# A change to a kernel

A Trainium2 kernel in raw Bass. Each change is traced through the code before it is run; then its result is given, and at the end why.

## The inputs

From the reference program:

~~~python
kernel_name = 'mk_decoder_postln_d1_seqx_r4_3c8a14'
~~~

The reference program's inputs, by name, type and shape:

~~~text
x: float32 [16, 128, 256]
ctx_1024: float32 [16, 128, 256]
L0_attn_wq: float32 [16, 256, 16]
L0_attn_bq: float32 [16, 1, 16]
L0_attn_wk: float32 [16, 256, 16]
L0_attn_bk: float32 [16, 1, 16]
L0_attn_wv: float32 [16, 256, 16]
L0_attn_bv: float32 [16, 1, 16]
L0_attn_wo: float32 [256, 256]
L0_attn_bo: float32 [256]
L0_xattn_w: float32 [256]
L0_xattn_u: float32 [256]
L0_ffn_Wg: float32 [8, 256]
L0_ffn_W1: float32 [8, 256, 1024]
L0_ffn_b1: float32 [8, 1024]
L0_ffn_W2: float32 [8, 1024, 256]
L0_ffn_b2: float32 [8, 256]
~~~

## The kernel

This version passes the check below. Parts that the changes do not touch are left out, as marked.

~~~python
from contextlib import ExitStack
import concourse.bass as bass
from concourse import mybir
F32 = mybir.dt.float32
F32R = mybir.dt.float32r
F16 = mybir.dt.float16
BF16 = mybir.dt.bfloat16
ALU = mybir.AluOpType
ACT = mybir.ActivationFunctionType
AX_X = mybir.AxisListType.X
P = 128
EPS = 1e-5
def decoder_layer(nc, x, ctx_in, wq, wk, wv, wo, cols, bv, bo, wg, w1, b1, w2, b2, out):
    B, S, D = x.shape
    E, _, F = w1.shape
    H = 16
    DH = D // H
    C = D // P
    HC = H // C
    HQ = HC // 2
    FC = F // P
    G = FC // 2
    PAIR = 2
    NPAIR = B // PAIR
    TOK = PAIR * S
    BOTH = 2 * TOK
    VW = DH + 1
    QUADS = PAIR * C * 2
    UNITS = PAIR * C
    SLOTS = 2 * G
    RING = 4
    PW = C * F // G
    assert S == P and C == 2 and DH == 16 and BOTH == 512 and NPAIR * PAIR == B
    assert SLOTS * E > ROUTE_STEP[-1] and E % 2 == 0
    with ExitStack() as ctx:
        def sb(name, shape, dt=F32):
            return ctx.enter_context(nc.sbuf_tensor(name, shape, dt))
        def sem(name):
            return ctx.enter_context(nc.semaphore(name))
        ident = sb("ident", [P, P])
        head_mask = sb("head_mask", [P, HC])
# ... lines 42 to 45 left out
        bqk = sb("bqk", [P, 2, C])
# ... lines 47 to 67 left out
        q_hi = sb("q_hi", [P, C, PAIR * S], F32R)
        q_lo = sb("q_lo", [P, C, PAIR * S], F32R)
        k_both = sb("k_both", [P, 2, C, PAIR * S])
        k_hi = sb("k_hi", [P, C, PAIR * S], F32R)
        kd = sb("kd", [P, 2, PAIR, HC, S], F32R)
# ... lines 73 to 76 left out
        neg_max = sb("neg_max", [P, QUADS, HQ])
        probs = sb("probs", [P, 2, 2, HQ, S])
# ... lines 79 to 115 left out
        h_hi = sb("h_hi", [P, G, BOTH], F32R)
        h_lo = sb("h_lo", [P, G, BOTH], F32R)
# ... lines 118 to 127 left out
        up_ps = [ctx.enter_context(nc.psum_tensor(f"up_ps{i}", [P, BOTH], F32)) for i in range(2)]
        down_ps = [ctx.enter_context(nc.psum_tensor(f"down_ps{i}", [P, 512], F32)) for i in range(2)]
        bank = [ctx.enter_context(nc.psum_tensor(f"bank{i}", [P, 512], F32)) for i in range(4)]
        def group(w, g):
            return w.rearrange("p (c f) -> p c f", c=C)[:, :, g * F // G:(g + 1) * F // G]
        def by_chunk(t):
            return t[:].rearrange("p (c n) -> p c n", c=C)
        def by_head(t):
            return t[:].rearrange("p (h t) -> p h t", h=HQ)
        def by_tile(t):
            return t[:].rearrange("p (j d) -> p j d", j=PAIR)
        def by_cjt(t):
            return t[:].rearrange("p (c j t) -> p c j t", c=C, j=PAIR)
        consts_loaded = sem("consts_loaded")
        masks_made = sem("masks_made")
        proj_loaded = sem("proj_loaded")
        proj_hi_ready = sem("proj_hi_ready")
# ... lines 145 to 152 left out
        xt_ready = sem("xt_ready")
        q_ps = sem("q_ps")
        k_ps = sem("k_ps")
        v_ps = sem("v_ps")
        q_hi_ready = sem("q_hi_ready")
        q_ready = sem("q_ready")
        k_hi_ready = sem("k_hi_ready")
        k_rest_ready = sem("k_rest_ready")
        kd_ready = sem("kd_ready")
        v_step = sem("v_step")
        scores_ps = sem("scores_ps")
        max_ready = sem("max_ready")
        shifted = sem("shifted")
        probs_ready = sem("probs_ready")
        pt_ps = sem("pt_ps")
        pt_hi_ready = sem("pt_hi_ready")
        pt_ready = sem("pt_ready")
        pv_ps = sem("pv_ps")
        inv_ready = sem("inv_ready")
        att_ready = sem("att_ready")
        att_t_ps = sem("att_t_ps")
        att_hi_ready = sem("att_hi_ready")
# ... lines 175 to 222 left out
        up_done = sem("up_done")
        gelu_done = sem("gelu_done")
        h_hi_ready = sem("h_hi_ready")
        h_ready = sem("h_ready")
        down_done = sem("down_done")
        added = sem("added")
        CONSTS = 8
        def first(p):
            return isinstance(p, int) and p == 0
        block = ctx.enter_context(nc.Block())
        @block.sync
        def _(sp):
            def load_pair(p):
                sp.wait_ge(xt_ps, p)
                sp.wait_ge(x_bo_ready, p)
                sp.dma_start(x_in[:], x[bass.ds(PAIR * p, PAIR)].rearrange("j s d -> s j d")).then_inc(x_loaded, 16)
                sp.wait_ge(ctx_t_ps, p)
                sp.dma_start(ctx_sb[:], ctx_in[bass.ds(PAIR * p, PAIR)].rearrange("j s d -> s j d")).then_inc(ctx_loaded, 16)
            def load_w1(e, n, parity, reused=True):
                if reused:
                    sp.wait_ge(w1_ready, G * (n - 1))
                w = w1[e] if isinstance(e, int) else w1[bass.ds(e, 1)].rearrange("a r f -> (a r) f")
                sp.dma_start(w1_raw[:, parity].rearrange("p (c f) -> p c f", c=C), w.rearrange("(c p) f -> p c f", p=P))\
                    .then_inc(w1_loaded[parity], 16)
            def load_w2(e, n, parity, reused=True):
                if reused:
                    sp.wait_ge(w2_ready, G * (n - 1))
                w = w2[e] if isinstance(e, int) else w2[bass.ds(e, 1)].rearrange("a r d -> (a r) d")
                sp.dma_start(w2_raw[:, parity].rearrange("p (c d) -> p c d", c=FC), w.rearrange("(c p) d -> p c d", p=P))\
                    .then_inc(w2_loaded[parity], 16)
            def store(b):
                sp.wait_ge(out_ready, b + 1)
                sp.dma_start(out[bass.ds(PAIR * b, PAIR)].rearrange("j s d -> s j d"), acc[:]).then_inc(stored, 16)
                sp.wait_ge(stored, 16 * (b + 1))
                sp.sem_inc(acc_free, 1)
            sp.sem_inc(acc_free, 1)
            sp.dma_start(x_in[:], x[0:PAIR].rearrange("j s d -> s j d")).then_inc(x_loaded, 16)
            for i, w in enumerate((wq, wk, wv, wo)):
                sp.dma_start(projections[:, i], w.rearrange("(c p) d -> p c d", p=P)).then_inc(proj_loaded, 16)
            sp.dma_start(bqk[:], cols[:, 0:2, :]).then_inc(consts_loaded, 16)
            sp.dma_start(wu[:], cols[:, 2:4, :]).then_inc(consts_loaded, 16)
            sp.dma_start(bv_all[:], bv.rearrange("(a d) -> a d", a=1).to_broadcast([P, D])).then_inc(consts_loaded, 16)
            sp.dma_start(bo_all[:], bo.rearrange("(a d) -> a d", a=1).to_broadcast([P, D])).then_inc(consts_loaded, 16)
            for c in range(C):
                sp.dma_start(wg_raw[:, c, :], wg[c]).then_inc(consts_loaded, 16)
            sp.dma_start(b1_all[:], b1).then_inc(consts_loaded, 16)
            sp.dma_start(b2_raw[:], b2).then_inc(consts_loaded, 16)
            sp.dma_start(ctx_sb[:], ctx_in[0:PAIR].rearrange("j s d -> s j d")).then_inc(ctx_loaded, 16)
            load_w1(0, 0, 0, reused=False)
            load_w2(0, 0, 0, reused=False)
            load_w1(1, 1, 1, reused=False)
            sp.wait_ge(proj_ready, 4)
            load_w2(1, 1, 1, reused=False)
            load_pair(1)
            def load_weights(b):
                for e in range(E):
                    load_w1((e + 2) % E, b * E + (e + 2), e % 2)
                    load_w2((e + 2) % E, b * E + (e + 2), e % 2)
            with sp.Fori(0, NPAIR - 2) as b:
                load_weights(b)
                load_pair(b + 2)
                store(b)
            load_weights(NPAIR - 2)
            store(NPAIR - 2)
            with sp.Fori(0, E // 2 - 1) as k:
                for j in range(2):
                    load_w1(k * 2 + (j + 2), k * 2 + ((NPAIR - 1) * E + j + 2), j)
                    load_w2(k * 2 + (j + 2), k * 2 + ((NPAIR - 1) * E + j + 2), j)
            store(NPAIR - 1)
        @block.tensor
        def _(pe):
            def product(ps, hi, lo, rhs_hi, rhs_lo, first=True, last=True):
                nc.tensor.matmul(ps, hi, rhs_hi, start=first, stop=False)
                nc.tensor.matmul(ps, hi, rhs_lo, start=False, stop=False)
                return nc.tensor.matmul(ps, lo, rhs_hi, start=False, stop=last)
            def project(ps, which, c):
                for kc in range(C):
                    cols = slice(c * P, (c + 1) * P)
                    mm = product(ps, proj_hi[:, which, kc, cols], proj_lo[:, which, kc, cols],
                                 xt_hi[:, kc, :], xt_lo[:, kc, :], kc == 0, kc == C - 1)
                return mm
            def project_rows(ps, which, j):
                for kc in range(C):
                    rows = slice(j * S, (j + 1) * S)
                    mm = product(ps, xt_hi[:, kc, rows], xt_lo[:, kc, rows],
                                 proj_hi[:, which, kc, :], proj_lo[:, which, kc, :], kc == 0, kc == C - 1)
                return mm
            def turn(dst, src):
                for c in range(C):
                    for j in range(PAIR):
                        mm = nc.tensor.transpose(dst[:, c, j * S:(j + 1) * S], src[:, j, c * P:(c + 1) * P], ident[:])
                return mm
            def scores(p, u):
                c, j = divmod(u, PAIR)
                if j == 0:
                    pe.wait_ge(kd_ready, C * p + (c + 1))
                rows = slice(j * S, (j + 1) * S)
                if u == 2:
                    pe.wait_ge(att_ready, UNITS * p + 2)
                for i in range(2):
                    if u % 2:
                        pe.wait_ge(shifted, QUADS * p + (2 * u - 1 + i))
                    heads = slice(i * HQ, (i + 1) * HQ)
                    product(by_head(bank[i]), q_hi[:, c, rows], q_lo[:, c, rows],
                            kd[:, 0, j, heads, :], kd[:, 1, j, heads, :]).then_inc(scores_ps, 1)
            def turn_probs(p, u):
                if u == 0 and not first(p):
                    pe.wait_ge(x2_ready, p)
                for i in range(2):
                    g = 2 * u + i
                    pe.wait_ge(probs_ready, QUADS * p + (g + 1))
                    for h in range(HQ):
                        mm = nc.tensor.transpose(by_head(bank[2 + i])[:, h, :], probs[:, u % 2, i, h, :], ident[:])
                    mm.then_inc(pt_ps, 1)
            def weigh_values(p, u):
                c, j = divmod(u, PAIR)
                if u == 0:
                    pe.wait_ge(v_step, 5 * (p + 1))
                if u % 2 == 0:
                    pe.wait_ge(shifted, QUADS * p + (2 * u + 4))
                for i in range(2):
                    pe.wait_ge(pt_ready, QUADS * p + (2 * u + i + 1))
                    for h in range(HQ):
                        slot = i * HQ + h
                        ps = bank[u % 2][:, slot * VW:(slot + 1) * VW]
                        head = c * HC + i * HQ + h
                        hi, lo = pt_hi[:, i, h, :], pt_lo[:, i, h, :]
                        nc.tensor.matmul(ps, hi, v_hi[:, j, head, :], start=True, stop=False)
                        nc.tensor.matmul(ps, hi, v_mid[:, j, head, :], start=False, stop=False)
                        nc.tensor.matmul(ps, hi, v_lo[:, j, head, :], start=False, stop=False)
# ... lines 353 to 355 left out
            def attend(p, s):
                if s == X_STEP:
                    pe.wait_ge(x_loaded, 16 * (p + 1))
                    turn(by_chunk(bank[0]), x_in).then_inc(xt_ps, 1)
                if s == QK_STEP:
                    if first(p):
                        pe.wait_ge(proj_ready, 2)
                    else:
                        pe.wait_ge(ctx_t_ready, p)
                    pe.wait_ge(xt_ready, p + 1)
                    project(by_chunk(bank[1])[:, 0, :], 0, 0)
                    project(by_chunk(bank[1])[:, 1, :], 0, 1).then_inc(q_ps, 1)
                    project(by_chunk(bank[2])[:, 0, :], 1, 0)
                    project(by_chunk(bank[2])[:, 1, :], 1, 1).then_inc(k_ps, 1)
                if s == V_STEP:
                    if first(p):
                        pe.wait_ge(proj_ready, 4)
                    else:
                        pe.wait_ge(x2_biased, p)
                    project_rows(by_tile(bank[3])[:, 0, :], 2, 0)
                    project_rows(by_tile(bank[3])[:, 1, :], 2, 1).then_inc(v_ps, 1)
                if s == SCORE_STEP[0]:
                    pe.wait_ge(q_ready, p + 1)
                    if not first(p):
                        pe.wait_ge(exps_ready, p)
                for u in range(UNITS):
                    if s == SCORE_STEP[u]:
                        scores(p, u)
                    if s == TURN_STEP[u]:
                        turn_probs(p, u)
                    if s == VALUE_STEP[u]:
                        weigh_values(p, u)
                if s == ATT_STEP:
                    pe.wait_ge(att_ready, UNITS * (p + 1))
                    turn(by_chunk(bank[2]), att).then_inc(att_t_ps, 1)
                if s == WO_STEP:
                    pe.wait_ge(att_t_ready, p + 1)
                    project_rows(by_tile(bank[3])[:, 0, :], 3, 0)
                    project_rows(by_tile(bank[3])[:, 1, :], 3, 1).then_inc(wo_ps, 1)
                if s == CTX_STEP:
                    pe.wait_ge(ctx_loaded, 16 * (p + 1))
                    turn(by_chunk(bank[1]), ctx_sb).then_inc(ctx_t_ps, 1)
                if s == Y1_STEP:
                    pe.wait_ge(y1_ready, p + 1)
                    turn(by_chunk(bank[0]), y1).then_inc(y1t_ps, 1)
                if s == BACK_STEP:
                    pe.wait_ge(mix_ready, p + 1)
                    for j in range(PAIR):
                        for c in range(C):
                            mm = nc.tensor.transpose(by_tile(bank[2])[:, j, c * P:(c + 1) * P], mix[:, c, j, :], ident[:])
                    mm.then_inc(x2_ps, 1)
            def route(b, part):
                if part == 0:
                    pe.wait_ge(x2_ready, b + 1)
                    for c in range(C):
                        for t in range(PAIR):
                            mm = nc.tensor.transpose(bank[c][:, t * S:(t + 1) * S], x2[:, t, c * P:(c + 1) * P], ident[:])
                        mm.then_inc(x2t_ps, 1)
                if part == 1:
                    if first(b):
                        pe.wait_ge(dve_setup, DVE_SETUP)
                    pe.wait_ge(x2t_ready, C * (b + 1))
                    for kc in range(C):
                        mm = product(bank[2][:, 0:TOK], wg_hi[:, kc, :], wg_lo[:, kc, :],
                                     next_hi[:, kc, :], next_lo[:, kc, :], kc == 0, kc == C - 1)
                    mm.then_inc(logits_t_ps, 1)
                if part == 2:
                    pe.wait_ge(logits_t_ready, b + 1)
                    for t in range(PAIR):
                        mm = nc.tensor.transpose(bank[3][:, t * P:(t + 1) * P], logits_t[:, t * S:(t + 1) * S], ident[:])
                    mm.then_inc(logits_ps, 1)
                if part == 4:
                    pe.wait_ge(gate_ready, b + 1)
                    for t in range(PAIR):
                        mm = nc.tensor.transpose(bank[2][0:E, t * S:(t + 1) * S], next_gate[:, t, :], ident[:])
                    mm.then_inc(gate_t_ps, 1)
                if part == 5:
                    pe.wait_ge(gate_t_ready, b + 1)
                    for t in range(PAIR):
                        rows = slice(t * S, (t + 1) * S)
                        mm = product(by_tile(bank[3])[:, t, :], gt_hi[:, rows], gt_lo[:, rows], b2_hi[:], b2_lo[:])
                    mm.then_inc(b2_ps, 1)
# ... lines 438 to 447 left out
            def down(n, g):
                pe.wait_ge(w2_ready, G * n + (g + 1))
                pe.wait_ge(h_ready, G * n + (g + 1))
                for k in range(2):
                    c = 2 * g + k
                    for t in range(PAIR):
                        cols = slice(k * TOK + t * S, k * TOK + (t + 1) * S)
                        mm = product(down_ps[t][:, 0:D], h_hi[:, g, cols], h_lo[:, g, cols],
                                     w2h[:, c, :], w2l[:, c, :], c == 0, c == FC - 1)
                        if c == FC - 1:
                            mm.then_inc(down_done, 1)
            def expert(n, g):
                if g < G:
                    up(n, g)
                else:
                    down(n, g - G)
            pe.wait_ge(masks_made, MASKS)
            for s in ALL_STEPS:
                attend(0, s)
                if s in ROUTE_STEP:
                    route(0, ROUTE_STEP.index(s))
            with pe.Fori(0, NPAIR - 1) as b:
                pe.wait_ge(x2t_moved, b * 2 + 2)
                for e in range(E):
                    for g in range(SLOTS):
                        s = e * SLOTS + g
                        expert(b * E + e, g)
# ... lines 475 to 485 left out
                for g in range(SLOTS):
                    expert(e + (NPAIR - 1) * E, g)
        @block.scalar
        def _(act):
            def attend(p, s):
                if s == X_STEP:
                    act.wait_ge(xt_ps, p + 1)
                    nc.scalar.activation(xt_hi[:], by_chunk(bank[0]), ACT.Copy).then_inc(xt_hi_ready, 1)
                if s == QK_STEP:
                    act.wait_ge(q_ps, p + 1)
                    for dst in (q_all, q_hi):
                        for c in range(C):
                            a = nc.scalar.activation(dst[:, c, :], by_chunk(bank[1])[:, c, :], ACT.Identity,
                                                     bias=bq_scaled[:, c:c + 1], scale=DH ** -0.5)
                    a.then_inc(q_hi_ready, 1)
                    act.wait_ge(k_ps, p + 1)
                    for dst in (k_both[:, 0], k_hi):
                        for c in range(C):
                            a = nc.scalar.activation(dst[:, c, :], by_chunk(bank[2])[:, c, :], ACT.Identity,
                                                     bias=bqk[:, 1, c:c + 1])
                    a.then_inc(k_hi_ready, 1)
                for u in range(UNITS):
                    if s == EXP_STEP[u]:
                        for i in range(2):
                            act.wait_ge(shifted, QUADS * p + (2 * u + i + 1))
                            nc.scalar.activation(probs[:, u % 2, i], probs[:, u % 2, i], ACT.Exp).then_inc(probs_ready, 1)
                    if s == TURN_STEP[u]:
                        for i in range(2):
                            g = 2 * u + i
                            act.wait_ge(pt_ps, QUADS * p + (g + 1))
                            if u > 0:
                                act.wait_ge(pv_ps, QUADS * p + (g - 1))
                            nc.scalar.activation(pt_hi[:, i], by_head(bank[2 + i]), ACT.Copy).then_inc(pt_hi_ready, 1)
                if s == ATT_STEP:
                    act.wait_ge(att_t_ps, p + 1)
                    nc.scalar.activation(xt_hi[:], by_chunk(bank[2]), ACT.Copy).then_inc(att_hi_ready, 1)
                if s == CTX_STEP:
                    act.wait_ge(ctx_t_ps, p + 1)
                    nc.scalar.activation(ctx_t[:], by_cjt(bank[1]), ACT.Copy).then_inc(ctx_t_ready, 1)
                if s == XEXP_STEP:
                    act.wait_ge(y1t_ps, p + 1)
                    k = by_cjt(bank[0])
                    nc.scalar.activation(exp_k[:], k, ACT.Exp)
                    nc.scalar.activation(inc_b[:, :, :, 2:S], k[:, :, :, 1:S - 1], ACT.Exp, scale=-1.0)
                    for c in range(C):
                        nc.scalar.activation(exp_uk[:, c], k[:, c], ACT.Exp, bias=wu[:, 1, c:c + 1])
                    a = nc.scalar.activation(y1t[:], k, ACT.Copy)
                    a.then_inc(exps_ready, 1)
            def route(b, part):
                if part == 0:
                    for c in range(C):
                        act.wait_ge(x2t_ps, C * b + (c + 1))
                        nc.scalar.activation(next_hi[:, c, :], bank[c][:, 0:TOK], ACT.Copy).then_inc(x2t_hi_ready, 1)
                if part == 1:
                    act.wait_ge(logits_t_ps, b + 1)
                    nc.scalar.activation(logits_t, bank[2][:, 0:TOK], ACT.Copy).then_inc(logits_t_ready, 1)
                if part == 3:
                    act.wait_ge(route_step, 4 * b + 2)
                    nc.scalar.activation(route_exps[:], logits[:], ACT.Exp).then_inc(route_exp, 1)
                if part == 4:
                    act.wait_ge(gate_t_ps, b + 1)
                    nc.scalar.activation(gt_hi, bank[2][0:E, 0:TOK], ACT.Copy).then_inc(gate_hi_ready, 1)
            def hidden_hi(n, g):
                act.wait_ge(gelu_done, G * n + (g + 1))
                nc.scalar.activation(h_hi[:, g, :], h_all[:, g, :], ACT.Copy).then_inc(h_hi_ready, 1)
            def hidden(n, e, g):
                act.wait_ge(up_done, G * n + (g + 1))
                for k in range(2):
                    bias = (b1_all[:, e * FC + 2 * g + k:e * FC + 2 * g + k + 1] if isinstance(e, int)
# ... lines 555 to 562 left out
            def move():
                nc.scalar.activation(x2t_hi[:], next_hi[:].bitcast(F32), ACT.Copy).then_inc(x2t_moved, 1)
            def split_projection(i):
                nc.scalar.activation(proj_hi[:, i], projections[:, i], ACT.Copy).then_inc(proj_hi_ready, 1)
            act.wait_ge(proj_loaded, 16 * 4)
            split_projection(0)
            split_projection(1)
            attend(0, X_STEP)
            split_projection(2)
            split_projection(3)
            act.wait_ge(consts_loaded, 16 * CONSTS)
            nc.scalar.activation(bq_scaled[:], bqk[:, 0, :], ACT.Copy, scale=DH ** -0.5).then_inc(act_setup, 1)
            nc.scalar.activation(b2_hi[:], b2_raw[:], ACT.Copy).then_inc(act_setup, 1)
            act.wait_ge(dve_setup, 1)
            nc.scalar.activation(wg_hi[:, :, 0:E], wg_raw[:], ACT.Copy).then_inc(act_setup, 1)
            act.wait_ge(act_setup, 3)
            for s in ALL_STEPS[X_STEP + 1:]:
                attend(0, s)
                if s == V_STEP:
                    nc.scalar.activation(decay[:, 0, :], wu[:, 0, :], ACT.Exp, scale=-1.0)
                    nc.scalar.activation(decay[:, 1, :], wu[:, 0, :], ACT.Exp).then_inc(decay_ready, 1)
                if s in ROUTE_STEP:
                    route(0, ROUTE_STEP.index(s))
                if s == MOVE_STEP:
                    move()
            with act.Fori(0, NPAIR - 1) as b:
                for e in range(E):
                    for g in range(SLOTS):
# ... lines 591 to 609 left out
        def _(dve):
            def low(dst, src, hi):
                return nc.vector.tensor_tensor(dst, src, hi.bitcast(F32), ALU.subtract)
            def moments_of(src, which, step, base):
# ... lines 614 to 621 left out
                i.then_inc(step, 1)
            def norm(src, dst, which, rstd_done, base):
                dve.wait_ge(rstd_done, base + 1)
                for j in range(len(src)):
                    i = nc.vector.tensor_scalar(dst[j], src[j], moments[:, which, j, 0:1], rstd[:, which, j:j + 1],
                                                ALU.subtract, ALU.mult)
                return i
            def diagonal(p, c, part):
                if c == 0 and part == 0:
                    dve.wait_ge(k_rest_ready, p + 1)
                if c > 0 and part == 0:
                    dve.wait_ge(scores_ps, QUADS * p + 2 * PAIR * c)
                for h in (2 * part, 2 * part + 1):
                    i = nc.vector.tensor_scalar(kd[:, :, :, h, :], k_both[:, :, c, :].rearrange("p a (j t) -> p a j t", j=PAIR),
                                                head_mask[:, h:h + 1], None, ALU.mult)
                if h == HC - 1:
                    i.then_inc(kd_ready, 1)
            def heads(t):
                return t[:].rearrange("p j (h e) -> p j h e", h=H)
            def attend(p, s):
                if s == X_STEP:
                    dve.wait_ge(xt_hi_ready, p + 1)
                    low(xt_lo[:], by_chunk(bank[0]), xt_hi[:]).then_inc(xt_ready, 1)
                if s == QK_STEP + 1:
                    dve.wait_ge(q_hi_ready, p + 1)
                    low(q_lo[:], q_all[:], q_hi[:]).then_inc(q_ready, 1)
                    dve.wait_ge(k_hi_ready, p + 1)
                    low(k_both[:, 1], k_both[:, 0], k_hi[:]).then_inc(k_rest_ready, 1)
                if s == V_STEP:
                    dve.wait_ge(v_ps, p + 1)
                    for j in range(PAIR):
                        i = nc.vector.tensor_tensor(v_all[:, j], by_tile(bank[3])[:, j], bv_all[:], ALU.add)
                    i.then_inc(v_step, 1)
                if s == VSPLIT_STEP:
                    dve.wait_ge(v_step, 5 * p + 1)
                    nc.vector.tensor_copy(v_hi[:, :, :, 0:DH], heads(v_all)).then_inc(v_step, 1)
                    dve.wait_ge(v_step, 5 * p + 2)
                    nc.vector.tensor_tensor(heads(v_all), heads(v_all), v_hi[:, :, :, 0:DH], ALU.subtract).then_inc(v_step, 1)
                    dve.wait_ge(v_step, 5 * p + 3)
                    nc.vector.tensor_copy(v_mid[:, :, :, 0:DH], heads(v_all)).then_inc(v_step, 1)
                    dve.wait_ge(v_step, 5 * p + 4)
                    nc.vector.tensor_tensor(v_lo[:, :, :, 0:DH], heads(v_all), v_mid[:, :, :, 0:DH], ALU.subtract).then_inc(v_step, 1)
                for c in range(C):
                    for part in range(HC // 2):
                        if s == DIAGONAL_STEP[c][part]:
                            diagonal(p, c, part)
                for u in range(UNITS):
                    c, j = divmod(u, PAIR)
                    if s == SCORE_STEP[u]:
                        for i in range(2):
                            g = 2 * u + i
                            dve.wait_ge(scores_ps, QUADS * p + (g + 1))
                            nc.vector.tensor_reduce(neg_max[:, g, :], by_head(bank[i]), AX_X, ALU.max,
                                                    negate=True).then_inc(max_ready, 1)
                        for i in range(2):
                            g = 2 * u + i
                            dve.wait_ge(max_ready, QUADS * p + (g + 1))
                            if u >= 2:
                                dve.wait_ge(pt_ps, QUADS * p + (g - 3))
                            nc.vector.tensor_tensor(probs[:, u % 2, i], by_head(bank[i]),
                                                    neg_max[:, g, :].rearrange("p (h a) -> p h a", a=1).to_broadcast([P, HQ, S]),
                                                    ALU.add).then_inc(shifted, 1)
                    if s == TURN_STEP[u]:
                        for i in range(2):
                            g = 2 * u + i
                            dve.wait_ge(pt_hi_ready, QUADS * p + (g + 1))
                            nc.vector.tensor_tensor(pt_lo[:, i], by_head(bank[2 + i]), pt_hi[:, i], ALU.subtract)\
                                .then_inc(pt_ready, 1)
                    if s == VALUE_STEP[u]:
                        dve.wait_ge(pv_ps, QUADS * p + (2 * u + 2))
                        rows = bank[u % 2][:, 0:HC * VW].rearrange("p (h e) -> p h e", h=HC)
                        nc.vector.reciprocal(inv_sum[:, u, :], rows[:, :, DH]).then_inc(inv_ready, 1)
                        dve.wait_ge(inv_ready, UNITS * p + (u + 1))
                        nc.vector.tensor_tensor(att[:, j, c * P:(c + 1) * P].rearrange("p (h e) -> p h e", h=HC), rows[:, :, 0:DH],
                                                inv_sum[:, u, :].rearrange("p (h a) -> p h a", a=1).to_broadcast([P, HC, DH]),
                                                ALU.mult).then_inc(att_ready, 1)
                if s == ATT_STEP:
                    dve.wait_ge(att_hi_ready, p + 1)
                    low(xt_lo[:], by_chunk(bank[2]), xt_hi[:]).then_inc(att_t_ready, 1)
                if s == WO_STEP:
                    dve.wait_ge(wo_ps, p + 1)
# ... lines 703 to 740 left out
            def over_experts(v):
                return v[:].rearrange("p (t a) -> p t a", a=1).to_broadcast([P, PAIR, E])
            def route(b, part):
                if part == 0:
                    for c in range(C):
                        dve.wait_ge(x2t_hi_ready, C * b + (c + 1))
                        low(next_lo[:, c, :], bank[c][:, 0:TOK], next_hi[:, c, :]).then_inc(x2t_ready, 1)
                if part == 2:
                    dve.wait_ge(logits_ps, b + 1)
                    lg = bank[3][:, 0:PAIR * P].rearrange("p (t e) -> p t e", t=PAIR)[:, :, 0:E]
                    nc.vector.tensor_reduce(route_max[:], lg, AX_X, ALU.max, negate=True).then_inc(route_step, 1)
                    dve.wait_ge(route_step, 4 * b + 1)
                    nc.vector.tensor_tensor(logits[:], lg, over_experts(route_max), ALU.add).then_inc(route_step, 1)
                if part == 3:
                    dve.wait_ge(route_exp, b + 1)
                    nc.vector.tensor_reduce(route_sum[:], route_exps[:], AX_X, ALU.add).then_inc(route_step, 1)
                    dve.wait_ge(route_step, 4 * b + 3)
                    nc.vector.reciprocal(route_inv[:], route_sum[:]).then_inc(route_step, 1)
                    dve.wait_ge(route_step, 4 * b + 4)
                    nc.vector.tensor_tensor(next_gate[:], route_exps[:], over_experts(route_inv), ALU.mult).then_inc(gate_ready, 1)
                if part == 4:
                    dve.wait_ge(gate_hi_ready, b + 1)
                    low(gt_lo, bank[2][0:E, 0:TOK], gt_hi).then_inc(gate_t_ready, 1)
                if part == 5:
                    dve.wait_ge(b2_ps, b + 1)
                    nc.vector.tensor_tensor(x2[:], by_tile(bank[3]), x2[:], ALU.add).then_inc(x2_biased, 1)
            def take_gates(b):
                dve.wait_ge(gate_ready, b + 1)
                nc.vector.tensor_copy(gate[:], next_gate[:]).then_inc(gates_taken, 1)
            def hidden_lo(n, g):
                dve.wait_ge(h_hi_ready, G * n + (g + 1))
                low(h_lo[:, g, :], h_all[:, g, :], h_hi[:, g, :]).then_inc(h_ready, 1)
            def add_expert(n, e, first=False):
                for t in range(PAIR):
                    dve.wait_ge(down_done, PAIR * n + (t + 1))
                    weight = gate[:, t, e:e + 1] if isinstance(e, int) else gate[:, t, bass.ds(e, 1)]
                    nc.vector.scalar_tensor_tensor(out=acc[:, t, :], in0=down_ps[t][:, 0:D], scalar=weight,
                                                   in1=x2[:, t, :] if first else acc[:, t, :],
                                                   op0=ALU.mult, op1=ALU.add).then_inc(added, 1)
            def split_w2(n, parity, half):
                dve.wait_ge(w2_loaded[parity], 16 * (half + 1))
                for g in range(G):
                    cols = slice(g * PW, (g + 1) * PW)
                    nc.vector.tensor_copy(w2_hi[:, cols], w2_raw[:, parity, cols]).then_inc(w2_hi_ready, 1)
            def split_w1(n, parity, half, groups):
                if 0 in groups:
                    dve.wait_ge(w1_loaded[parity], 16 * (half + 1))
                for g in groups:
                    nc.vector.tensor_copy(group(w1_hi[:], g), group(w1_raw[:, parity], g)).then_inc(w1_hi_ready, 1)
            def expert(n, e, g, parity, half, start=False, last=False):
                if 0 < g < G:
                    hidden_lo(n, g - 1)
                if g == G - 1:
                    hidden_lo(n, g)
                if g in W1_GROUPS and not last:
                    split_w1(n + 1, 1 - parity, half + parity, W1_GROUPS[g])
                if g == SLOTS - 1:
                    add_expert(n, e, start)
                    if not last:
                        split_w2(n + 1, 1 - parity, half + parity)
            def move():
                nc.vector.tensor_copy(x2t_lo[:], next_lo[:].bitcast(F32)).then_inc(x2t_moved, 1)
            def finish(b, part):
                tiles = [acc[:, t] for t in range(PAIR)]
                if part == 0:
                    dve.wait_ge(added, PAIR * E * (b + 1))
                    moments_of(tiles, 2, ln3_step, b)
                else:
                    norm(tiles, tiles, 2, ln3_rstd, b).then_inc(out_ready, 1)
            def split_projection(i):
                dve.wait_ge(proj_hi_ready, i + 1)
                low(proj_lo[:, i], projections[:, i], proj_hi[:, i]).then_inc(proj_ready, 1)
            nc.vector.memset(wg_hi[:].bitcast(F32), 0.0)
            nc.vector.memset(spare[:], 0.0)
# ... lines 815 to 822 left out
            nc.vector.tensor_tensor_scan(ramp[:], ones[:], ones[:], 0.0, ALU.mult, ALU.add).then_inc(dve_setup, 1)
            dve.wait_ge(dve_setup, 3)
            nc.vector.tensor_scalar(ramp[:], ramp[:], -2.0, 0.0, ALU.add, ALU.max)
            split_projection(0)
            split_projection(1)
            attend(0, X_STEP)
            split_projection(2)
            split_projection(3)
            dve.wait_ge(masks_made, MASKS)
            for s in ALL_STEPS[X_STEP + 1:]:
                attend(0, s)
                if s == WO_STEP:
                    split_w1(0, 0, 0, range(G))
                if s == REC_STEP[-1]:
                    split_w2(0, 0, 0)
                if s == V_STEP:
                    dve.wait_ge(act_setup, 3)
                    low(wg_lo[:, :, 0:E], wg_raw[:], wg_hi[:, :, 0:E])
                    low(b2_lo[:], b2_raw[:], b2_hi[:]).then_inc(dve_setup, 1)
                if s == ATT_STEP:
                    dve.wait_ge(decay_ready, 1)
                    for i in range(2):
                        for c in range(C):
                            a = nc.vector.tensor_scalar(decay_row[:, i, c, :], ones[:], decay[:, i, c:c + 1], None, ALU.mult)
                    a.then_inc(dve_setup, 1)
                    dve.wait_ge(dve_setup, DVE_SETUP)
                if s in ROUTE_STEP:
                    route(0, ROUTE_STEP.index(s))
                if s == MOVE_STEP:
                    move()
            take_gates(0)
# ... lines 854 to 891 left out
        def _(pool):
# ... lines 893 to 899 left out
            def attend(p, s):
                if s == X_STEP:
                    pool.wait_ge(x_loaded, 16 * (p + 1))
                    if not first(p):
                        pool.wait_ge(y1_sum, p)
                    for j in range(PAIR):
                        i = nc.gpsimd.tensor_tensor(x_bo[:, j], x_in[:, j], bo_all[:], ALU.add)
                    i.then_inc(x_bo_ready, 1)
                if s == WO_STEP:
                    root(0, PAIR, ln1_step, ln1_eps, ln1_rstd, p)
                if s == MIX_A_STEP:
                    pool.wait_ge(xa_step, 6 * p + 2)
                    pool.wait_ge(exps_ready, p + 1)
                    nc.gpsimd.tensor_tensor(y1t[:], y1t[:], scan_a[:], ALU.add).then_inc(mix_a_ready, 1)
                if s == BACK_STEP:
                    root(1, PAIR, ln2_step, ln2_eps, ln2_rstd, p)
            def split_w2(n, g, parity):
                pool.wait_ge(w2_hi_ready, G * n + (g + 1))
                cols = slice(g * PW, (g + 1) * PW)
                nc.gpsimd.tensor_tensor(w2_lo[:, cols], w2_raw[:, parity, cols], w2_hi[:, cols].bitcast(F32),
                                        ALU.subtract).then_inc(w2_ready, 1)
            def split_w1(n, g, parity):
                pool.wait_ge(w1_hi_ready, G * n + (g + 1))
                nc.gpsimd.tensor_tensor(group(w1_lo[:], g), group(w1_raw[:, parity], g), group(w1_hi[:], g).bitcast(F32),
                                        ALU.subtract).then_inc(w1_ready, 1)
            def expert(n, g, parity, last=False):
                if g < G - 1:
                    split_w2(n, g + 1, parity)
                elif g < SLOTS - 1 and not last:
                    split_w1(n + 1, g - (G - 1), 1 - parity)
                elif g == SLOTS - 1 and not last:
                    split_w2(n + 1, 0, 1 - parity)
            def finish(b):
                root(2, PAIR, ln3_step, ln3_eps, ln3_rstd, b)
            nc.gpsimd.memset(ident[:], 0.0).then_inc(masks_made, 1)
            nc.gpsimd.memset(head_mask[:], 1.0).then_inc(masks_made, 1)
            nc.gpsimd.memset(power[:], -0.5)
            nc.gpsimd.memset(eps_row[:], EPS).then_inc(masks_made, 1)
            pool.wait_ge(masks_made, 3)
            nc.gpsimd.affine_select(out=ident[:], in_=ident[:], compare_op=ALU.not_equal, fill=1.0,
                                    base=0, pattern=[[-1, P]], channel_multiplier=1).then_inc(masks_made, 1)
            nc.gpsimd.affine_select(out=head_mask[:], in_=head_mask[:], compare_op=ALU.is_ge, fill=0.0,
                                    base=0, pattern=[[-DH, HC]], channel_multiplier=1).then_inc(masks_made, 1)
            pool.wait_ge(masks_made, 5)
            nc.gpsimd.affine_select(out=head_mask[:], in_=head_mask[:], compare_op=ALU.is_ge, fill=0.0,
                                    base=DH - 1, pattern=[[DH, HC]], channel_multiplier=-1).then_inc(masks_made, 1)
            pool.wait_ge(consts_loaded, 16 * CONSTS)
            attend(0, X_STEP)
            for s in ALL_STEPS[X_STEP + 1:]:
                attend(0, s)
                if s == WO_STEP:
                    for g in range(G):
                        split_w1(0, g, 0)
            split_w2(0, 0, 0)
            with pool.Fori(0, NPAIR - 1) as b:
                for e in range(E):
                    for g in range(SLOTS):
                        attend(b + 1, e * SLOTS + g)
                        expert(b * E + e, g, e % 2)
                finish(b)
            first_n = (NPAIR - 1) * E
            for g in range(SLOTS):
                expert(first_n, g, 0)
            with pool.Fori(0, E // 2 - 1) as k:
                for j in range(1, 3):
                    for g in range(SLOTS):
                        expert(k * 2 + (first_n + j), g, j % 2)
            for g in range(SLOTS):
                expert(NPAIR * E - 1, g, 1, last=True)
            finish(NPAIR - 1)
X_STEP, QK_STEP, V_STEP, VSPLIT_STEP = 1, 3, 5, 13
SCORE_STEP = [8, 10, 24, 26]
EXP_STEP = [12, 13, 28, 29]
TURN_STEP = [14, 17, 30, 32]
VALUE_STEP = [16, 19, 31, 34]
ATT_STEP, CTX_STEP, WO_STEP, NORM1_STEP, Y1_STEP = 36, 37, 38, 40, 42
XEXP_STEP, MIX_A_STEP, BACK_STEP, NORM2_STEP = 44, 51, 53, 55
DIAGONAL_STEP = [[4, 5, 5, 6], [19, 20, 21, 22]]
REC_STEP = [48, 49, 50, 52]
ROUTE_STEP = [57, 59, 60, 61]
GATE_STEP = [0, 2]
W1_GROUPS = {2: [0], 3: [1], 4: [2, 3]}
MOVE_STEP = 61
ALL_STEPS = range(64)
MASKS = 6
DVE_SETUP = 5
def kernel(**inputs):
    import numpy as _np
    import concourse.bacc as _bacc
    from concourse.bass_utils import run_bass_kernel_spmd as _run
    a = {k.replace("L0_", ""): _np.asarray(v) for k, v in inputs.items()}
    D = a["x"].shape[2]
    E, F = a["ffn_b1"].shape
    by_in = lambda w: w.transpose(1, 0, 2).reshape(D, D)
    laid = {
        "x": a["x"], "ctx": a["ctx_1024"],
        "wq": by_in(a["attn_wq"]), "wk": by_in(a["attn_wk"]), "wv": by_in(a["attn_wv"]), "wo": a["attn_wo"].T,
        "cols": _np.stack([a[k].reshape(D // 128, 128).T for k in ("attn_bq", "attn_bk", "xattn_w", "xattn_u")], axis=1),
        "bv": a["attn_bv"].reshape(D), "bo": a["attn_bo"],
        "wg": a["ffn_Wg"].T.reshape(D // 128, 128, E),
        "w1": a["ffn_W1"],
        "b1": a["ffn_b1"].reshape(E, F // 128, 128).transpose(2, 0, 1).reshape(128, E * F // 128),
        "w2": a["ffn_W2"], "b2": a["ffn_b2"],
    }
    nc = _bacc.Bacc("TRN2", target_bir_lowering=False, num_devices=1)
    arrays, args = {}, []
    for name, v in laid.items():
        arrays[f"in_{name}_dram"] = _np.ascontiguousarray(v)
        args.append(nc.dram_tensor(f"in_{name}_dram", v.shape, mybir.dt.from_np(v.dtype), kind="ExternalInput").ap())
    out = nc.dram_tensor("out_dram", a["x"].shape, F32, kind="ExternalOutput").ap()
    decoder_layer(nc, *args, out)
    return _run(nc, [arrays], core_ids=[0]).results[0]["out_dram"]
~~~

## The check

Each version is built for the chip and then run in the instruction-level simulator with its race detector on. The run must end, and the outputs must be finite and agree with the reference within bounds. A version can fail by a data race, a semaphore race, a deadlock, NaN or inf, wrong values, a read of memory that it has not written, or a refusal by the build. The simulator fills memory that was never written with NaN and refuses most reads of bytes that still belong to an earlier tile. The race detector takes semaphore waits and drains, with what follows from them, as order. Queue order serves between TensorE's matmuls and transposes, except in the row-tile case below; on another engine it does not order a compute instruction's write after an earlier compute instruction's read, whatever the distance. It also counts as data races, when nothing orders them, two engines on one PSUM bank and 32-partition quadrant, reads included; two matmuls from different row tiles of one tiling mode into one bank and quadrant; and two Pool instructions in which different Q7 cores both read or both write the same 16 partitions, the cores being counted from each operand's start partition. A wait on an engine's compute instruction covers its earlier compute instructions. Most reads of SBUF or PSUM bytes last written under another tensor's name are refused, padding included.

## Change 1, to the kernel above

~~~diff
--- before.py
+++ after.py
@@ -159,6 +159,7 @@
         k_hi_ready = sem("k_hi_ready")
         k_rest_ready = sem("k_rest_ready")
         kd_ready = sem("kd_ready")
+        first_keys_ready = sem("first_keys_ready")
         v_step = sem("v_step")
         scores_ps = sem("scores_ps")
         max_ready = sem("max_ready")
@@ -229,6 +230,14 @@
         CONSTS = 8
         def first(p):
             return isinstance(p, int) and p == 0
+        def score_banks(p, u):
+            return (bank, up_ps, down_ps, up_ps)[u] if first(p) else bank
+        first_keys = [t[:].rearrange("p g (a t) -> p (g a) t", t=S).rearrange("p (j h) t -> p j h t", j=PAIR)
+                      for t in (h_hi, h_lo)]
+        def keys(p, c, j, heads):
+            if first(p) and c == 1:
+                return [t[:, j, heads, :] for t in first_keys]
+            return kd[:, 0, j, heads, :], kd[:, 1, j, heads, :]
         block = ctx.enter_context(nc.Block())
         @block.sync
         def _(sp):
@@ -314,17 +323,21 @@
                 return mm
             def scores(p, u):
                 c, j = divmod(u, PAIR)
-                if j == 0:
-                    pe.wait_ge(kd_ready, C * p + (c + 1))
+                if first(p) and u == 2:
+                    pe.wait_ge(first_keys_ready, 1)
+                elif j == 0:
+                    pe.wait_ge(kd_ready, 1 if first(p) else C * p + c)
                 rows = slice(j * S, (j + 1) * S)
-                if u == 2:
+                if u == 2 and not first(p):
                     pe.wait_ge(att_ready, UNITS * p + 2)
                 for i in range(2):
-                    if u % 2:
+                    if u % 2 and not first(p):
                         pe.wait_ge(shifted, QUADS * p + (2 * u - 1 + i))
-                    heads = slice(i * HQ, (i + 1) * HQ)
-                    product(by_head(bank[i]), q_hi[:, c, rows], q_lo[:, c, rows],
-                            kd[:, 0, j, heads, :], kd[:, 1, j, heads, :]).then_inc(scores_ps, 1)
+                    if u == 3 and first(p):
+                        pe.wait_ge(shifted, 3 + i)
+                    keys_hi, keys_lo = keys(p, c, j, slice(i * HQ, (i + 1) * HQ))
+                    product(by_head(score_banks(p, u)[i]), q_hi[:, c, rows], q_lo[:, c, rows],
+                            keys_hi, keys_lo).then_inc(scores_ps, 1)
             def turn_probs(p, u):
                 if u == 0 and not first(p):
                     pe.wait_ge(x2_ready, p)
@@ -338,8 +351,12 @@
                 c, j = divmod(u, PAIR)
                 if u == 0:
                     pe.wait_ge(v_step, 5 * (p + 1))
-                if u % 2 == 0:
+                if u % 2 == 0 and not first(p):
                     pe.wait_ge(shifted, QUADS * p + (2 * u + 4))
+                if first(p) and u < 2:
+                    pe.wait_ge(shifted, 2)
+                if first(p) and u >= 2:
+                    pe.wait_ge(att_ready, u - 1)
                 for i in range(2):
                     pe.wait_ge(pt_ready, QUADS * p + (2 * u + i + 1))
                     for h in range(HQ):
@@ -363,10 +380,10 @@
                     else:
                         pe.wait_ge(ctx_t_ready, p)
                     pe.wait_ge(xt_ready, p + 1)
+                    project(by_chunk(bank[2])[:, 0, :], 1, 0)
+                    project(by_chunk(bank[2])[:, 1, :], 1, 1).then_inc(k_ps, 1)
                     project(by_chunk(bank[1])[:, 0, :], 0, 0)
                     project(by_chunk(bank[1])[:, 1, :], 0, 1).then_inc(q_ps, 1)
-                    project(by_chunk(bank[2])[:, 0, :], 1, 0)
-                    project(by_chunk(bank[2])[:, 1, :], 1, 1).then_inc(k_ps, 1)
                 if s == V_STEP:
                     if first(p):
                         pe.wait_ge(proj_ready, 4)
@@ -462,7 +479,7 @@
                 else:
                     down(n, g - G)
             pe.wait_ge(masks_made, MASKS)
-            for s in ALL_STEPS:
+            for s in FIRST_ORDER:
                 attend(0, s)
                 if s in ROUTE_STEP:
                     route(0, ROUTE_STEP.index(s))
@@ -492,18 +509,26 @@
                     act.wait_ge(xt_ps, p + 1)
                     nc.scalar.activation(xt_hi[:], by_chunk(bank[0]), ACT.Copy).then_inc(xt_hi_ready, 1)
                 if s == QK_STEP:
+                    act.wait_ge(k_ps, p + 1)
+                    for dst in (k_both[:, 0], k_hi):
+                        for c in range(C):
+                            a = nc.scalar.activation(dst[:, c, :], by_chunk(bank[2])[:, c, :], ACT.Identity,
+                                                     bias=bqk[:, 1, c:c + 1])
+                    a.then_inc(k_hi_ready, 1)
                     act.wait_ge(q_ps, p + 1)
                     for dst in (q_all, q_hi):
                         for c in range(C):
                             a = nc.scalar.activation(dst[:, c, :], by_chunk(bank[1])[:, c, :], ACT.Identity,
                                                      bias=bq_scaled[:, c:c + 1], scale=DH ** -0.5)
                     a.then_inc(q_hi_ready, 1)
-                    act.wait_ge(k_ps, p + 1)
-                    for dst in (k_both[:, 0], k_hi):
-                        for c in range(C):
-                            a = nc.scalar.activation(dst[:, c, :], by_chunk(bank[2])[:, c, :], ACT.Identity,
-                                                     bias=bqk[:, 1, c:c + 1])
-                    a.then_inc(k_hi_ready, 1)
+                    if first(p):
+                        act.wait_ge(masks_made, MASKS)
+                        act.wait_ge(k_rest_ready, 1)
+                        for h in range(HC):
+                            for part, t in enumerate(first_keys):
+                                a = nc.scalar.activation(t[:, :, h, :], k_both[:, part, 1, :].rearrange("p (j t) -> p j t", j=PAIR),
+                                                         ACT.Copy, scale=head_mask[:, h:h + 1])
+                        a.then_inc(first_keys_ready, 1)
                 for u in range(UNITS):
                     if s == EXP_STEP[u]:
                         for i in range(2):
@@ -576,7 +601,7 @@
             act.wait_ge(dve_setup, 1)
             nc.scalar.activation(wg_hi[:, :, 0:E], wg_raw[:], ACT.Copy).then_inc(act_setup, 1)
             act.wait_ge(act_setup, 3)
-            for s in ALL_STEPS[X_STEP + 1:]:
+            for s in FIRST_ORDER[1:]:
                 attend(0, s)
                 if s == V_STEP:
                     nc.scalar.activation(decay[:, 0, :], wu[:, 0, :], ACT.Exp, scale=-1.0)
@@ -643,10 +668,14 @@
                     dve.wait_ge(xt_hi_ready, p + 1)
                     low(xt_lo[:], by_chunk(bank[0]), xt_hi[:]).then_inc(xt_ready, 1)
                 if s == QK_STEP + 1:
+                    dve.wait_ge(k_hi_ready, p + 1)
+                    low(k_both[:, 1], k_both[:, 0], k_hi[:]).then_inc(k_rest_ready, 1)
                     dve.wait_ge(q_hi_ready, p + 1)
                     low(q_lo[:], q_all[:], q_hi[:]).then_inc(q_ready, 1)
-                    dve.wait_ge(k_hi_ready, p + 1)
-                    low(k_both[:, 1], k_both[:, 0], k_hi[:]).then_inc(k_rest_ready, 1)
+                for c in range(C):
+                    for part in range(HC // 2):
+                        if s == DIAGONAL_STEP[c][part] and not (first(p) and c == 1):
+                            diagonal(p, c, part)
                 if s == V_STEP:
                     dve.wait_ge(v_ps, p + 1)
                     for j in range(PAIR):
@@ -661,24 +690,20 @@
                     nc.vector.tensor_copy(v_mid[:, :, :, 0:DH], heads(v_all)).then_inc(v_step, 1)
                     dve.wait_ge(v_step, 5 * p + 4)
                     nc.vector.tensor_tensor(v_lo[:, :, :, 0:DH], heads(v_all), v_mid[:, :, :, 0:DH], ALU.subtract).then_inc(v_step, 1)
-                for c in range(C):
-                    for part in range(HC // 2):
-                        if s == DIAGONAL_STEP[c][part]:
-                            diagonal(p, c, part)
                 for u in range(UNITS):
                     c, j = divmod(u, PAIR)
                     if s == SCORE_STEP[u]:
                         for i in range(2):
                             g = 2 * u + i
                             dve.wait_ge(scores_ps, QUADS * p + (g + 1))
-                            nc.vector.tensor_reduce(neg_max[:, g, :], by_head(bank[i]), AX_X, ALU.max,
+                            nc.vector.tensor_reduce(neg_max[:, g, :], by_head(score_banks(p, u)[i]), AX_X, ALU.max,
                                                     negate=True).then_inc(max_ready, 1)
                         for i in range(2):
                             g = 2 * u + i
                             dve.wait_ge(max_ready, QUADS * p + (g + 1))
                             if u >= 2:
                                 dve.wait_ge(pt_ps, QUADS * p + (g - 3))
-                            nc.vector.tensor_tensor(probs[:, u % 2, i], by_head(bank[i]),
+                            nc.vector.tensor_tensor(probs[:, u % 2, i], by_head(score_banks(p, u)[i]),
                                                     neg_max[:, g, :].rearrange("p (h a) -> p h a", a=1).to_broadcast([P, HQ, S]),
                                                     ALU.add).then_inc(shifted, 1)
                     if s == TURN_STEP[u]:
@@ -829,13 +854,12 @@
             split_projection(2)
             split_projection(3)
             dve.wait_ge(masks_made, MASKS)
-            for s in ALL_STEPS[X_STEP + 1:]:
+            for s in FIRST_ORDER[1:]:
                 attend(0, s)
-                if s == WO_STEP:
+                if s == Y1_STEP:
                     split_w1(0, 0, 0, range(G))
-                if s == REC_STEP[-1]:
                     split_w2(0, 0, 0)
-                if s == V_STEP:
+                if s == ATT_STEP:
                     dve.wait_ge(act_setup, 3)
                     low(wg_lo[:, :, 0:E], wg_raw[:], wg_hi[:, :, 0:E])
                     low(b2_lo[:], b2_raw[:], b2_hi[:]).then_inc(dve_setup, 1)
@@ -945,9 +969,9 @@
                                     base=DH - 1, pattern=[[DH, HC]], channel_multiplier=-1).then_inc(masks_made, 1)
             pool.wait_ge(consts_loaded, 16 * CONSTS)
             attend(0, X_STEP)
-            for s in ALL_STEPS[X_STEP + 1:]:
+            for s in FIRST_ORDER[1:]:
                 attend(0, s)
-                if s == WO_STEP:
+                if s == Y1_STEP:
                     for g in range(G):
                         split_w1(0, g, 0)
             split_w2(0, 0, 0)
@@ -974,13 +998,16 @@
 VALUE_STEP = [16, 19, 31, 34]
 ATT_STEP, CTX_STEP, WO_STEP, NORM1_STEP, Y1_STEP = 36, 37, 38, 40, 42
 XEXP_STEP, MIX_A_STEP, BACK_STEP, NORM2_STEP = 44, 51, 53, 55
-DIAGONAL_STEP = [[4, 5, 5, 6], [19, 20, 21, 22]]
+DIAGONAL_STEP = [[4, 4, 5, 5], [19, 20, 21, 22]]
 REC_STEP = [48, 49, 50, 52]
 ROUTE_STEP = [57, 59, 60, 61]
 GATE_STEP = [0, 2]
 W1_GROUPS = {2: [0], 3: [1], 4: [2, 3]}
 MOVE_STEP = 61
-ALL_STEPS = range(64)
+FIRST_ORDER = ([X_STEP, QK_STEP, QK_STEP + 1, V_STEP, SCORE_STEP[0], SCORE_STEP[1], EXP_STEP[0], EXP_STEP[1],
+                TURN_STEP[0], VALUE_STEP[0], SCORE_STEP[2], EXP_STEP[2], TURN_STEP[1], VALUE_STEP[1],
+                SCORE_STEP[3], EXP_STEP[3], TURN_STEP[2], VALUE_STEP[2], TURN_STEP[3], VALUE_STEP[3]]
+               + list(range(ATT_STEP, MOVE_STEP + 1)))
 MASKS = 6
 DVE_SETUP = 5
 def kernel(**inputs):
~~~

### Trace

1. Hunks in order.
- New semaphore `first_keys_ready`.
- Helpers `score_banks`, `first_keys` (views of `h_hi`, `h_lo`) and `keys`.
- `scores`: new waits on `kd_ready`, `shifted` and `first_keys_ready`; pair 0 uses `bank`, `up_ps`, `down_ps`, `up_ps`.
- `weigh_values`: pair 0 waits on `shifted` 2 or `att_ready` u-1.
- PE and ACT at `QK_STEP`: k before q; ACT adds 16 masked copies into `first_keys`.
- All four compute loops: `FIRST_ORDER` replaces `ALL_STEPS`.
- DVE: k before q, `diagonal` moved above V and skipped for pair 0 c=1; score reads come from `score_banks`.
- DVE: `split_w1`/`split_w2` go to Y1, the `wg_lo`/`b2_lo` split goes to ATT; Pool `split_w1` goes to Y1.
- `DIAGONAL_STEP[0]` becomes [4, 4, 5, 5].

2. Shapes of `first_keys`. `W1_GROUPS` names groups 0 to 3, so G=4; BOTH=512, t=128, so (g a) = 16 = PAIR 2 × HC 8. `t[:, j, heads, :]` is [P, 4, 128], 512 columns, matching `by_head`, which is one 2 KiB bank. The dtype is F32R as in `kd`, so the matmul operands agree.

3. Legality of the new activation. `ACT.Copy, scale=head_mask[:, h:h+1]` uses a [128,1] scale pointer; the Trainium skill's ScalarE page gives ACTIVATE scale and bias as immediates or per-partition pointers. Input `k_both[:, part, 1, :]` as [P, 2, 128] matches output `t[:, :, h, :]`. Values: part 0 is full k rounded to F32R under a 0/1 mask, which is what `diagonal` stores in `kd[:, 0]`; part 1 is `k_both[:, 1]`, the remainder. `head_mask` is read after `masks_made` 6, and the Pool increments are 3, then 2, then 1. All 16 (h, part) blocks are written before the one increment, which covers the earlier ACT instructions.

4. Can the new ACT wait on `k_rest_ready` cycle? ACT order: k (`k_hi_ready`), q (`q_hi_ready`), then wait `k_rest_ready` 1. DVE at step 4: wait `k_hi_ready`, produce `k_rest_ready`, then wait `q_hi_ready`. PE increments `k_ps` first, then `q_ps`. Each wait is met by something issued earlier, so no cycle forms.

5. `kd_ready` counts. Pair 0 increments only for c=0 (part 3, step 5): total 1. Pair 1: c=0 gives 2, c=1 gives 3. The wait `C * p + c` is 2 and 3. A middle pair p has 1+2(p-1)+c+1 = 2p+c. Agreement holds to the last pair. For p≥1, c=1 still waits `scores_ps` 8p+4, so units 0 and 1 have read `kd` before it is overwritten.

6. Pair 0 order on each engine.
- PE: X, QK, V, S0, S1, T0, V0, S2, T1, V1, S3, T2, V2, T3, V3.
- ACT: exp0, exp1, T0, exp2, T1, exp3, T2, T3.
- DVE: k/q split with diagonals, V, S0, S1, value split (13), T0, V0, S2, T1, V1, S3, T2, V2, T3, V3.

Is step 13 present? `EXP_STEP[1]` is 13, equal to `VSPLIT_STEP`, and it occurs once, so `v_step` reaches 5 before V0. The steps of `DIAGONAL_STEP[1]` are guarded for pair 0.

7. Deadlock trace. T0 needs `probs_ready` 1, 2 (exp0, after `shifted` 1, 2). V0 needs `pt_ready` 1, 2. DVE V0 needs `pv_ps` 2, whose increments are in left-out lines; the old waits use the same count. DVE S2 needs `scores_ps` 5, 6, and `pt_ps` 1, 2 from T0. ACT exp2 needs `shifted` 5, 6, issued by DVE before its T1. PE T1 needs `probs_ready` 3, 4 from exp1. ACT T1 needs `pt_ps` 3, 4 and `pv_ps` 1, 2. DVE S3 needs `scores_ps` 7, 8 and `pt_ps` 3, 4, all after T1/V1. PE S3 needs `shifted` 3, 4 from S1. T2 needs exp2; T3 needs exp3. Everything advances.

8. PSUM banks in pair 0.
- S0 on bank[0], bank[1]: DVE has read bank[0] before `xt_ready`; ACT has read bank[1] before `q_hi_ready`, hence before `q_ready`, which PE waits on.
- S1 on `up_ps` and S2 on `down_ps`: first use.
- S3 on `up_ps[i]`: `pe.wait_ge(shifted, 3 + i)` is the add for g=2+i, after both DVE reads of that bank.
- V0 on bank[0] and V1 on bank[1]: `shifted` 2 means g=0 and g=1 are read.
- V2 on bank[0]: `att_ready` 1 follows both unit 0 reads. V3: `att_ready` 2 for bank[1].
- T0 on bank[2]: `kd_ready` implies `k_hi_ready`, so ACT has read k. T0 on bank[3]: `probs_ready` implies a `shifted` issued after DVE's V reads.
- T1, T2 and T3 each follow the previous unit's `pt_ready` waits on PE, so ACT and DVE are finished there.

9. Are `up_ps`, `down_ps` safe when expert 0 first writes them? T3 waits `probs_ready` 8, which follows `shifted` 8, so all DVE score reads end before any later PE write. Part of `up` is left out, but this order needs only PE's earlier waits. All these products use `start=True` on their first matmul, which the PSUM page says overwrites.

10. `h_hi`, `h_lo` reuse. ACT's later `hidden_hi` write waits on gelu, itself behind PE's up products, which come after PE's reads in S2 and S3. DVE's `h_lo` write waits `h_hi_ready`, an ACT increment later than the ACT copies. Tensor names are unchanged, so no foreign-name read arises.

11. `k_both` on ACT: pair 0 now reads it on ACT, and pair 1 writes it on ACT; queue order would not suffice. The pair 1 write waits `k_ps` 2, and PE reached that after waiting `first_keys_ready` 1, so the copies are complete. DVE's `k_both[:, 1]` write in pair 1 waits `k_hi_ready` 2, behind the same ACT reads. Pair 0's DVE diagonal reads are covered by `kd_ready` 1.

12. k before q for p≥1: both projections still follow `ctx_t_ready` and `xt_ready`. bank[2] was last used by the gate transpose; route part 5 waits `gate_t_ready`. `GATE_STEP` [0, 2] precedes step 3, though the body lines are left out. `diagonal` at steps 4 and 5 waits `k_rest_ready`, produced just above it in step 4. The `kd` rewrite for c=0 is ordered by `k_hi_ready`, which follows PE's earlier scores.

13. `dve_setup`: the `wg_lo`/`b2_lo` increment and the decay increment both sit at ATT in that order, taking 3 to 4 to 5, before `wait_ge(dve_setup, DVE_SETUP)`. `decay_ready` comes from ACT at V_STEP, and `act_setup` 3 comes earlier still. PE needs 5 only at route part 1.

14. Moved splits. DVE at Y1 needs `w1_loaded[0]`, `w2_loaded[0]` 16, both loaded by SP without reuse waits. Pool's root for norm 1 stays at WO, before its Y1 waits on `w1_hi_ready`, so DVE's NORM1 wait is served first. Pool then reaches MIX_A; DVE never waits for Pool inside these splits. `w2_hi_ready` counts are unchanged. The range 36 to 61 keeps every printed later step, `MOVE_STEP` 61 included.

15. Weighing: no printed count, bank or buffer is left unordered. The riskiest access is S3's overwrite of `up_ps`, closed by `pe.wait_ge(shifted, 3 + i)`; next is the borrowed `h_hi`/`h_lo`, closed by `pe.wait_ge(first_keys_ready, 1)` and the later PE chain. Residual doubt lies in the left-out lines. The forecast is a pass.

Verdict before the run: it passes the check (chance of passing: 88 in 100).

### Result

The version passed the check.

## Why change 1 passed

A near version deadlocked:

~~~text
DeadlockException: Deadlock detected!
simulate(): machine quiescent with 45 timeline(s) still parked — deadlock:
  core 0 I-2305: parked on SemWait { wait: SyncWait { sync_type: semaphore, id: 145, ant_name: Some("y1t_ps"), wait_mode: sem_ge_imm, wait_value: Some(1), wait_reg: None }, receive_overhead_ns: 8 }
  core 0 I-2921: parked on SemWait { wait: SyncWait { sync_type: semaphore, id: 106, ant_name: Some("dve_setup"), wait_mode: sem_ge_imm, wait_value: Some(5), wait_reg: None }, receive_overhead_ns: 11 }
[cut]
~~~

From that version to this one:

~~~diff
--- before.py
+++ after.py
@@ -327,5 +327,5 @@
                     pe.wait_ge(first_keys_ready, 1)
                 elif j == 0:
-                    pe.wait_ge(kd_ready, C * p + (c + 1))
+                    pe.wait_ge(kd_ready, 1 if first(p) else C * p + c)
                 rows = slice(j * S, (j + 1) * S)
                 if u == 2 and not first(p):
@@ -860,5 +860,5 @@
                     split_w1(0, 0, 0, range(G))
                     split_w2(0, 0, 0)
-                if s == CTX_STEP:
+                if s == ATT_STEP:
                     dve.wait_ge(act_setup, 3)
                     low(wg_lo[:, :, 0:E], wg_raw[:], wg_hi[:, :, 0:E])
@@ -972,5 +972,5 @@
             for s in FIRST_ORDER[1:]:
                 attend(0, s)
-                if s == WO_STEP:
+                if s == Y1_STEP:
                     for g in range(G):
                         split_w1(0, g, 0)
@@ -992,5 +992,5 @@
                 expert(NPAIR * E - 1, g, 1, last=True)
             finish(NPAIR - 1)
-X_STEP, QK_STEP, V_STEP, VSPLIT_STEP = 1, 3, 5, 11
+X_STEP, QK_STEP, V_STEP, VSPLIT_STEP = 1, 3, 5, 13
 SCORE_STEP = [8, 10, 24, 26]
 EXP_STEP = [12, 13, 28, 29]
@@ -1006,5 +1006,5 @@
 MOVE_STEP = 61
 FIRST_ORDER = ([X_STEP, QK_STEP, QK_STEP + 1, V_STEP, SCORE_STEP[0], SCORE_STEP[1], EXP_STEP[0], EXP_STEP[1],
-                VSPLIT_STEP, TURN_STEP[0], VALUE_STEP[0], SCORE_STEP[2], EXP_STEP[2], TURN_STEP[1], VALUE_STEP[1],
+                TURN_STEP[0], VALUE_STEP[0], SCORE_STEP[2], EXP_STEP[2], TURN_STEP[1], VALUE_STEP[1],
                 SCORE_STEP[3], EXP_STEP[3], TURN_STEP[2], VALUE_STEP[2], TURN_STEP[3], VALUE_STEP[3]]
                + list(range(ATT_STEP, MOVE_STEP + 1)))
~~~

The easiest place to break was DVE's count on `dve_setup`. `dve.wait_ge(dve_setup, 3)` shows three increments made during setup; the `wg_lo`/`b2_lo` block adds one and the `decay_row` block adds one, which is `DVE_SETUP = 5`. The decay block ends with DVE's own `dve.wait_ge(dve_setup, DVE_SETUP)`. In this version both blocks test `if s == ATT_STEP:`, and the `wg_lo` block stands first, so the count goes 3, 4, 5 before that wait.

The near version tested `if s == CTX_STEP:` for the `wg_lo` block, one step later (37 against 36). At ATT the decay block brought the count to 4, and DVE then waited for a fifth increment that stood behind the wait in its own queue. The message shows this: one instruction is parked on `dve_setup` at value 5. The park on `y1t_ps` at 1 is likely ACT's wait at XEXP: PE's Y1 transpose needs `y1_ready`, which the blocked DVE was likely to supply from left-out lines.

The rule comes from the code and the message: a wait on an engine cannot be met by an increment issued later on that engine. Among the other new accesses, S3's overwrite of `up_ps` is ordered by `pe.wait_ge(shifted, 3 + i)` and the reads of the borrowed `h_hi`/`h_lo` by `first_keys_ready`. The near version also waited for `C * p + (c + 1)` on `kd_ready`, one above the total 2p+c for later pairs: pair 1 would have waited for 3 with the count at 2, and the third increment stands behind `scores_ps` 12. The run shown stopped in pair 0, before that wait.

On a chip. No chip run of this version is shown, and a pass in the simulator leaves that open.

The trace in hindsight. The forecast was right. Step 13 decided it: it put both `dve_setup` increments at ATT, in order, taking 3 to 4 to 5 before the wait, which is the point where the near version stopped. 

Recounted and holding: the `kd_ready` total 2p+c, the 16 ACT copies, and the `pt_ps` values 1, 2 then 3, 4. Step 7 on `pv_ps`, step 9 on `up`, step 10 on gelu, step 12 on the loop body and step 14 on `root` rest partly on left-out lines. The pass settles those doubts for the simulator only.

To carry over. When setup blocks that increment a counting semaphore are moved between steps, list every increment on the waiting engine in its new issue order, and check that the engine's own wait for the total comes after all of its own increments.
